# A change to a kernel

A Trainium2 kernel in raw Bass. Each change is traced through the code before it is run; then its result is given, and at the end why.

## The kernel

This version passes the check below. Parts that the changes do not touch are left out, as marked.

~~~python
import concourse.bass as bass
from concourse import mybir
from contextlib import ExitStack
T = 625
D = 1024
EDGES = 10000
EXPERTS = 8
TOP = 4
P = 128
KC = D // P
TT = 125
NT = T // TT
HT = 314
TP = 2 * HT
EC = EDGES // TT
GROUPS = (32, 32, 16)
CAP = 344
SLOT_TILES = [(0, P), (P, P), (2 * P, CAP - 2 * P)]
RING = 4
OV_SLOTS = P
OV_ROUNDS = -(-(T - CAP) // OV_SLOTS)
OV_ALL = OV_ROUNDS * OV_SLOTS
UNITS_UP = 2 * KC
UNITS_EXPERT = 3 * KC
U_GNN = 0
U_LIN0 = U_GNN + KC
U_SWI1 = U_LIN0 + KC
U_SHA = U_SWI1 + UNITS_UP
U_EXP = U_SHA + UNITS_EXPERT
U_SHB = U_EXP + EXPERTS * UNITS_EXPERT
U_LIN1 = U_SHB + UNITS_EXPERT
U_SWI2 = U_LIN1 + KC
UNITS = U_SWI2 + UNITS_UP
B_LIN0, B_S1A, B_S1B, B_LIN1, B_S2A, B_S2B = range(6)
def build(nc, x, src, dst, gnn_b, biases, gate, stream, out):
    f32 = mybir.dt.float32
    f32r = mybir.dt.float32r
    f16 = mybir.dt.float16
    bf16 = mybir.dt.bfloat16
    i32 = mybir.dt.int32
    u32 = mybir.dt.uint32
    ALU = mybir.AluOpType
    ACT = mybir.ActivationFunctionType
    AX = mybir.AxisListType
    h_rows_dram = nc.dram_tensor("h_rows_dram", (T, D), f32).ap()
    y_dram = nc.dram_tensor("y_dram", (EXPERTS * CAP, D), f32).ap()
    ov_dram = nc.dram_tensor("ov_dram", (EXPERTS * OV_ALL, D), f32).ap()
    x1_dram = nc.dram_tensor("x1_dram", (T, D), f32).ap()
    ctx = ExitStack()
    with ctx:
        def sb(name, shape, dt):
            return ctx.enter_context(nc.sbuf_tensor(name, shape, dt))
        def sem(name):
            return ctx.enter_context(nc.semaphore(name))
# ... lines 55 to 59 left out
        yrow = sb("yrow", [P, 3, D], f32)
        raw = sb("raw", [P, RING, D], f32)
        w_hi = sb("w_hi", [P, RING, D], f32r)
        w_lo = sb("w_lo", [P, RING, D], f32r)
        silu = sb("silu", [P, TP], f32)
        prod = sb("prod", [P, 2, TP], f32)
        ident = sb("ident", [P, P], f32)
        bias = sb("bias", [P, 6, KC], f32)
        stats = sb("stats", [P, NT, KC, 6], f32)
        sums = sb("sums", [P, 3, NT], f32)
        mv = sb("mv", [P, NT, 2], f32)
        rstd = sb("rstd", [P, NT], f32)
        dis = sb("dis", [P, NT], f32)
        brow = sb("brow", [P, NT], f32)
        ones = sb("ones", [P, 2], f32)
        lg = sb("lg", [P, NT, EXPERTS], f32)
        score = sb("score", [P, NT, EXPERTS], f32)
        rank = sb("rank", [P, NT, EXPERTS], f32)
        mask = sb("mask", [P, NT, EXPERTS], f32)
        mask16 = sb("mask16", [P, NT, EXPERTS], f16)
        slot = sb("slot", [P, NT, EXPERTS], f32)
        ykey = sb("ykey", [P, NT, EXPERTS], f32)
        pick = sb("pick", [P, NT, EXPERTS], f32)
        col1 = sb("col1", [P, NT], f32)
        top_row = sb("top_row", [P, TOP, NT], f32)
        top_idx = sb("top_idx", [P, TOP, NT], u32)
        top_w = sb("top_w", [P, TOP, NT], f32)
        used = sb("used", [P, EXPERTS], f32)
        most = sb("most", [P, 1], f32)
        most_i = sb("most_i", [P, 1], i32)
        ov_idx = sb("ov_idx", [P, TOP, NT], u32)
        ov_w = sb("ov_w", [P, TOP, NT], f32)
        tok_id = sb("tok_id", [P, NT], f16)
        slot_tok = sb("slot_tok", [P, EXPERTS * 3], u32)
        now_tok = sb("now_tok", [P, 3], u32)
        acc = ctx.enter_context(nc.psum_tensor("acc", [P, 8, 512], f32))
        TPB = 4
        def hl(t, n, w):
            return [t[:, s, 0:n * w].rearrange("p (k w) -> p k w", w=w) for s in range(2)]
        a_hi, a_lo = hl(act_a, KC, TP)
        b_hi, b_lo = hl(act_b, KC, TP)
        e_hi, e_lo = hl(act_x, KC, CAP)
        g_hi, g_lo = hl(act_b, KC, CAP)
        xs_hi, xs_lo = hl(act_a, NT, D)
        c_hi, c_lo = hl(act_x, NT, TP)
        counts = gath[:, 0:NT * TP].rearrange("p (i w) -> p i w", w=TP)
        grow = gath[:, 0:3 * D].rearrange("p (s d) -> p s d", d=D)
        gate_raw = gath[:, 0:D]
        gate_hi = act_x[:, 0, 0:D]
        gate_lo = act_x[:, 1, 0:D]
        logits_t = gath[0:EXPERTS, D:D + TP]
        yr = yrow[:, :, :].rearrange("p s d -> p (s d)")
        scratch16 = yr.bitcast(bf16)
        OHR = 4
        oh_dst = scratch16[:, 0:OHR * 626].rearrange("p (s w) -> p s w", w=626)
        oh_src = scratch16[:, OHR * 626:OHR * 626 + OHR * HT].rearrange("p (s w) -> p s w", w=HT)
        onehot = yr.bitcast(f16)[:, 0:2 * NT * CAP].rearrange("p (e i c) -> p e i c", e=2, i=NT)
        iota = yr.bitcast(f16)[:, 3776:3776 + TP]
        tri = yr.bitcast(f16)[:, 4416:4416 + TT]
        full16 = yr.bitcast(f16)[:, 4544:4544 + P]
        lower = yr[:, 2336:2336 + 64].rearrange("p (e j) -> p e j", j=EXPERTS)
        cmp_gt = yr[:, 2400:2400 + 320].rearrange("p (i e j) -> p i e j", i=NT, e=EXPERTS)
        cmp_eq = yr[:, 2720:2720 + 320].rearrange("p (i e j) -> p i e j", i=NT, e=EXPERTS)
        pw = prod[:, :, :].rearrange("p s w -> p (s w)")
        dst_f = pw[:, 0:EC]
        src_f = pw[:, EC:2 * EC]
        src_m = pw[:, 2 * EC:3 * EC]
        src_v = pw[:, 3 * EC:4 * EC]
        idx_i = pw[:, 4 * EC:6 * EC].bitcast(i32)
        upper_i = silu[:, 0:HT].bitcast(i32)
        lower_c = silu[:, HT:2 * HT]
        zeros = pw[:, 800:800 + HT // 2].bitcast(bf16)
        gnn_bb = yr[:, 0:D]
        def acc_dense(s):
            return acc[:, 2 * s:2 * s + 2, 0:HT]
        def halves(t):
            return t.rearrange("p (h n) -> p h n", h=2)
        def back_slot(k):
            return grow[0:TT, k, :] if k < 3 else yrow[0:TT, 0, :]
        def sum_slot(i):
            return yrow[0:TT, 1 + i % 2, :]
        def count_bank(g, i):
            return (NT * g + i) % 8
        def ysum(m):
            return rows[:, :, :].rearrange("p i d -> p (i d)")[:, m * TP:(m + 1) * TP]
        raw_loaded = [sem(f"raw_loaded{s}") for s in range(RING)]
        hi_split = sem("hi_split")
        lo_split = sem("lo_split")
        unit_done = sem("unit_done")
        const_ready = sem("const_ready")
        ident_zero = sem("ident_zero")
        tri_set = sem("tri_set")
        idx_loaded = sem("idx_loaded")
        x_loaded = sem("x_loaded")
        small_loaded = sem("small_loaded")
        onehot_ready = sem("onehot_ready")
        onehot_used = sem("onehot_used")
        counts_done = sem("counts_done")
        counts_read = sem("counts_read")
        banks_read = sem("banks_read")
        gnn_b_loaded = sem("gnn_b_loaded")
# ... lines 161 to 190 left out
        dve_chain = sem("dve_chain")
        chain = [dve_chain, 0]
        out_saved = sem("out_saved")
        class Stage:
            def __init__(self, name, base):
                self.base = base
                self.silu = sem(name + "_silu")
                self.prod = sem(name + "_prod")
                self.hi = sem(name + "_hi")
                self.lo = sem(name + "_lo")
# ... lines 201 to 223 left out
        routed = sem("routed")
# ... lines 225 to 249 left out
        OVS = RING - 1
# ... lines 251 to 277 left out
        def fullest(eng):
            eng.wait_ge(routed, 1)
            return eng.value_load(most_i[0:1, 0:1], min_val=0, max_val=T)
        block = ctx.enter_context(nc.Block())
        @block.sync
        def _(sp):
            sp.dma_start(idx_i[0:TT, 0:EC], dst).then_inc(idx_loaded, 16)
            sp.dma_start(idx_i[0:TT, EC:2 * EC], src).then_inc(idx_loaded, 16)
            sp.dma_start(rows[0:TT, :, :], x.rearrange("(i p) d -> p i d", p=TT)).then_inc(x_loaded, 16)
            for s in range(RING):
# ... lines 288 to 296 left out
        def arrived(eng, u, off):
            s = off % RING
            if isinstance(u, int):
                eng.wait_ge(raw_loaded[s], 16 * ((u + off) // RING + 1))
                if u + off >= RING:
                    eng.wait_ge(unit_done, u + off - RING + 1)
            else:
                eng.wait_ge(raw_loaded[s], u * (16 // RING) + 16 * (off // RING + 1))
                eng.wait_ge(unit_done, u + (off - RING + 1))
            return s
        def split_hi(u, off):
            s = arrived(nc.scalar, u, off)
            nc.scalar.activation(w_hi[:, s, :], raw[:, s, :], ACT.Copy).then_inc(hi_split, 1)
        def split_lo(u, off):
            s = arrived(nc.gpsimd, u, off)
            if isinstance(u, int):
                nc.gpsimd.wait_ge(hi_split, u + off + 1)
            else:
                nc.gpsimd.wait_ge(hi_split, u + (off + 1))
            nc.gpsimd.tensor_tensor(w_lo[:, s, :], raw[:, s, :], w_hi[:, s, :].bitcast(f32),
                                    ALU.subtract).then_inc(lo_split, 1)
        @block.gpsimd
        def _(pool):
            pool.iota(iota[:, :], [[1, TP]], base=0, channel_multiplier=0,
                      allow_small_or_imprecise_dtypes=True).then_inc(const_ready, 1)
            pool.iota(tok_id[:, :], [[TT, NT]], base=0, channel_multiplier=1,
                      allow_small_or_imprecise_dtypes=True).then_inc(const_ready, 1)
            pool.memset(zeros[:, :], 0.0).then_inc(const_ready, 1)
            pool.memset(ones[:, :], 1.0).then_inc(const_ready, 1)
            pool.memset(ident[:, :], 0.0).then_inc(ident_zero, 1)
            pool.wait_ge(ident_zero, 1)
            pool.affine_select(out=ident[:, :], in_=ident[:, :], compare_op=ALU.not_equal, fill=1.0, base=0,
# ... lines 329 to 335 left out
            pool.memset(tri[0:TT, :], 1.0).then_inc(tri_set, 1)
            pool.memset(full16[:, :], 1.0).then_inc(tri_set, 1)
            pool.memset(lower[:, :, :], 1.0).then_inc(tri_set, 1)
            pool.wait_ge(tri_set, 3)
# ... lines 340 to 346 left out
            def gather(e):
                pool.tensor_copy(now_tok[:, :], slot_tok[:, bass.ds(3 * e, 3)]).then_inc(now_ready, 1)
                pool.wait_ge(h_saved, 16)
                pool.wait_ge(now_ready, e + 1)
                pool.sem_inc(gather_go, 1)
                for n, (c0, cn) in enumerate(SLOT_TILES):
                    pool.indirect_dma_start(out=grow[0:cn, n, :], out_offset=None, in_=h_rows_dram,
                                            in_offset=bass.IndirectOffsetOnAxis(ap=now_tok[0:cn, n:n + 1], axis=0)
                                            ).then_inc(gathered, 16)
            for j in range(UNITS_EXPERT):
                if j == 12:
                    pool.wait_ge(routed, 1)
                    pool.wait_ge(tok_copied, 1)
                    pool.wait_ge(ln_tp, 2 * NT)
# ... lines 361 to 363 left out
            def save_y(e):
                pool.wait_ge(y_copied, e * KC + KC)
                pool.sem_inc(save_go, 1)
                for n, (c0, cn) in enumerate(SLOT_TILES):
                    pool.dma_start(y_dram[bass.ds(e * CAP + c0, cn), :],
                                   yrow[0:cn, n, :]).then_inc(y_saved, 16)
# ... lines 370 to 383 left out
            with pool.If(fullest(pool) > CAP):
                pool.wait_ge(y_saved, 16 * 3 * EXPERTS)
                pool.wait_ge(xe_tp, EXPERTS * KC)
                pool.iota(ov_iota, [[1, OV_ALL]], base=CAP, channel_multiplier=0,
                          allow_small_or_imprecise_dtypes=True).then_inc(ov_ready, 1)
                with pool.Fori(0, OV_ROUNDS) as c:
                    with pool.Fori(0, EXPERTS) as e:
# ... lines 391 to 428 left out
        def _(act):
# ... lines 430 to 447 left out
            for i in range(NT):
                act.wait_ge(counts_read, i + 1)
                act.activation(c_hi[0:TT, i, :], counts[0:TT, i, :], ACT.Copy).then_inc(counts_hi, 1)
            act.dma_start(gnn_bb[0:TT, :], gnn_b.partition_broadcast(TT)).then_inc(gnn_b_loaded, 16)
            act.wait_ge(deg_done, 1)
# ... lines 453 to 481 left out
            def linear_hi(st, o_hi, b):
                for m in range(KC):
                    split_hi(st.base, m + 3)
                    act.wait_ge(unit_done, st.base + m + 1)
                    act.activation(halves(o_hi[:, m, :]), acc_dense(m % 2), ACT.Identity,
                                   bias=bias[:, b, m:m + 1]).then_inc(st.hi, 1)
            def gated_pair(st, m, o_hi, b, last=False):
                if st.base + 2 * m + 3 < UNITS:
                    split_hi(st.base, 2 * m + 3)
                act.wait_ge(unit_done, st.base + 2 * m + 1)
                if m >= 1:
                    act.wait_ge(st.prod, m)
                kw = {} if b is None else {"bias": bias[:, b, m:m + 1]}
                act.activation(halves(silu[:, :]), acc_dense(0), ACT.Silu, **kw).then_inc(st.silu, 1)
                if st.base + 2 * m + 4 < UNITS:
                    split_hi(st.base, 2 * m + 4)
# ... lines 498 to 512 left out
            def expert_in_hi(e, m):
                act.wait_ge(xe_tp, e * KC + (m + 1))
                act.activation(e_hi[:, m, :], acc[:, TPB + 2 + m % 2, 0:CAP], ACT.Copy).then_inc(xe_hi, 1)
            for m in range(KC):
                split_hi(U_SHA + UNITS_UP, m + 3)
                act.wait_ge(unit_done, U_SHA + UNITS_UP + m + 1)
                if m == 0:
                    act.wait_ge(h_saved, 16)
                act.activation(halves(ysum(m)), acc_dense(m % 2), ACT.Copy).then_inc(sha_y, 1)
                expert_in_hi(0, m)
            def expert(e, nxt):
                base = e * UNITS_EXPERT + U_EXP
                for m in range(KC):
                    split_hi(base, 2 * m + 3)
                    act.wait_ge(unit_done, base + (2 * m + 1))
                    if m >= 1:
                        act.wait_ge(exp.prod, e * KC + m)
                    act.activation(silu[:, 0:CAP], acc[:, 2 * m % 4, 0:CAP], ACT.Silu).then_inc(exp.silu, 1)
                    split_hi(base, 2 * m + 4)
                    act.wait_ge(exp.prod, e * KC + (m + 1))
                    act.activation(g_hi[:, m, :], prod[:, m % 2, 0:CAP], ACT.Copy).then_inc(exp.hi, 1)
                for m in range(KC):
                    split_hi(base, UNITS_UP + m + 3)
                    act.wait_ge(unit_done, base + (UNITS_UP + m + 1))
                    if m >= 2:
                        act.wait_ge(y_tp, e * KC + (m - 1))
                    act.activation(prod[:, m % 2, 0:CAP], acc[:, m % 4, 0:CAP], ACT.Copy).then_inc(yt_copied, 1)
                    if nxt:
                        expert_in_hi(e + 1, m)
# ... lines 542 to 544 left out
            with act.If(fullest(act) > CAP):
                act.wait_ge(y_tp, EXPERTS * KC)
                with act.Fori(0, OV_ROUNDS) as c:
                    with act.Fori(0, EXPERTS) as e:
                        n = c * EXPERTS + e
                        def load_unit(j, count):
                            act.dma_start(ov_raw, stream[bass.ds(e * UNITS_EXPERT + U_EXP + j, 1), :, :]
                                          .rearrange("u p n -> (u p) n")).then_inc(ov_loaded, 16)
                            act.wait_ge(ov_loaded, count * 16 + 16)
                            act.activation(w_hi[:, OVS, :], ov_raw, ACT.Copy).then_inc(ov_hi, 1)
                            act.wait_ge(ov_unit, count + 1)
# ... lines 556 to 560 left out
                        with act.Fori(0, KC) as m:
                            load_unit(m * 2, n * UNITS_EXPERT + m * 2)
                            load_unit(m * 2 + 1, n * UNITS_EXPERT + m * 2 + 1)
                            act.activation(silu[:, 0:OV_SLOTS], acc[:, 0, 0:OV_SLOTS], ACT.Silu).then_inc(ov_silu, 1)
                            act.wait_ge(ov_prod, n * KC + m + 1)
                            act.activation(g_hi[:, bass.ds(m, 1), 0:OV_SLOTS].rearrange("p m t -> p (m t)"),
# ... lines 567 to 592 left out
        def _(dve):
            def link(ins):
                chain[1] += 1
                ins.then_inc(chain[0], 1)
                dve.wait_ge(chain[0], chain[1])
            dve.wait_ge(idx_loaded, 32)
            dve.tensor_copy(dst_f[0:TT, :], idx_i[0:TT, 0:EC])
            link(dve.tensor_copy(src_f[0:TT, :], idx_i[0:TT, EC:2 * EC]))
            link(dve.tensor_scalar(src_v[0:TT, :], src_f[0:TT, :], float(HT), None, ALU.is_ge))
            link(dve.scalar_tensor_tensor(out=src_m[0:TT, :], in0=src_v[0:TT, :], scalar=-float(HT),
                                          in1=src_f[0:TT, :], op0=ALU.mult, op1=ALU.add))
            link(dve.tensor_scalar(src_v[0:TT, :], src_v[0:TT, :], 4095.0, 1.0, ALU.mult, ALU.add))
            dve.wait_ge(const_ready, 6)
            def onehots(j, s):
                dve.tensor_scalar(oh_dst[0:TT, s, 0:T], iota[0:TT, 0:T], dst_f[0:TT, j], None, ALU.is_equal)
                dve.tensor_scalar(oh_src[0:TT, s, :], iota[0:TT, 0:HT], src_m[0:TT, j], src_v[0:TT, j],
                                  ALU.is_equal, ALU.mult).then_inc(onehot_ready, 1)
            def iteration(it):
                for s in range(OHR):
                    if isinstance(it, int):
                        if it >= 1:
                            dve.wait_ge(onehot_used, it * OHR + s + 1 - OHR)
                        onehots(slice(it * OHR + s, it * OHR + s + 1), s)
                    else:
                        dve.wait_ge(onehot_used, it * OHR + (s + 1 - OHR))
                        onehots(bass.ds(it * OHR + s, 1), s)
            def decode(g, i):
                if i == 0:
                    dve.wait_ge(counts_done, g + 1)
                v = acc[0:TT, count_bank(g, i), 0:HT]
                low, high = counts[0:TT, i, 0:HT], counts[0:TT, i, HT:TP]
                link(dve.tensor_scalar(upper_i[0:TT, :], v, 1.0 / 4096, -0.5 + 2.0 ** -13, ALU.mult, ALU.add))
                if g == 0:
                    dve.scalar_tensor_tensor(out=low, in0=upper_i[0:TT, :], scalar=-4096.0, in1=v,
                                             op0=ALU.mult, op1=ALU.add).then_inc(banks_read, 1)
                    link(dve.tensor_copy(high, upper_i[0:TT, :]))
                else:
                    dve.scalar_tensor_tensor(out=lower_c[0:TT, :], in0=upper_i[0:TT, :], scalar=-4096.0,
                                             in1=v, op0=ALU.mult, op1=ALU.add).then_inc(banks_read, 1)
                    dve.wait_ge(banks_read, NT * g + i + 1)
                    dve.tensor_tensor(low, low, lower_c[0:TT, :], ALU.add)
                    link(dve.tensor_tensor(high, high, upper_i[0:TT, :], ALU.add))
                if g == len(GROUPS) - 1:
                    own = counts[0:TT, i, i * TT:(i + 1) * TT]
                    dve.tensor_tensor(own, own, ident[0:TT, 0:TT], ALU.add).then_inc(counts_read, 1)
            iteration(0)
            with dve.Fori(1, GROUPS[0] // OHR) as it:
                iteration(it)
            at = GROUPS[0] // OHR
            for g in range(1, len(GROUPS)):
                iteration(at)
                decode(g - 1, 0)
                decode(g - 1, 1)
                for i in range(2, NT):
                    iteration(at + i - 1)
                    decode(g - 1, i)
                done, at = at + NT - 1, at + GROUPS[g] // OHR
                if g == 1:
                    dve.wait_ge(squares_ready, 1)
                    dve.tensor_scalar(mv[0:TT, :, 1], sums[0:TT, 1, :], 1.0 / D, 1e-5, ALU.mult,
                                      ALU.add).then_inc(var_ready, 1)
                if done < at:
                    with dve.Fori(done, at) as it:
                        iteration(it)
                if g == 1:
                    dve.wait_ge(root_ready, 1)
                    link(dve.reciprocal(rstd[0:TT, :], rstd[0:TT, :]))
                    dve.tensor_tensor(sums[0:TT, 2, :], sums[0:TT, 0, :], rstd[0:TT, :],
                                      ALU.mult).then_inc(shift_ready, 1)
            for i in range(NT):
                decode(len(GROUPS) - 1, i)
            for i in range(NT):
                dve.wait_ge(counts_hi, i + 1)
                dve.tensor_tensor(c_lo[0:TT, i, :], counts[0:TT, i, :], c_hi[0:TT, i, :].bitcast(f32),
                                  ALU.subtract).then_inc(counts_lo, 1)
            dve.wait_ge(deg_root, 1)
# ... lines 669 to 693 left out
            def tp_tokens(pair, i):
                b = TPB + 2 * pair + (i == 4)
                return acc[0:TT, b, (i % 4) * P:(i % 4) * P + P]
            last_stat = [None]
            def block_stats(m):
                dve.wait_ge(gnn_x1, m + 1)
                for i in range(NT):
                    last_stat[0] = dve.bn_stats(stats[0:TT, i, m, :], rows[0:TT, i, m * P:(m + 1) * P])
# ... lines 702 to 714 left out
            link(a)
            dve.tensor_scalar(mv[0:TT, :, 1], mv[0:TT, :, 1], 1e-5, None, ALU.add).then_inc(ln_var, 1)
            dve.wait_ge(ln_root, 1)
            link(dve.reciprocal(rstd[0:TT, :], rstd[0:TT, :]))
            def ln_low(i):
                for q in range(2):
                    dve.wait_ge(ln_hi, 2 * i + q + 1)
                    o = slice(4 * q, 4 * q + 4), slice(i * TT, (i + 1) * TT)
                    dve.tensor_tensor(a_lo[:, o[0], o[1]],
                                      acc[:, TPB + (2 * i + q) % 4, 0:4 * TT].rearrange("p (k t) -> p k t", k=4),
                                      a_hi[:, o[0], o[1]].bitcast(f32), ALU.subtract).then_inc(ln_lo, 1)
            for i in range(NT):
                if i >= 3:
                    dve.wait_ge(ln_tp, 2 * (i - 2))
                dve.tensor_scalar(grow[0:TT, i % 3, :], rows[0:TT, i, :], mv[0:TT, i, 0:1], rstd[0:TT, i:i + 1],
                                  ALU.subtract, ALU.mult).then_inc(ln_rows, 1)
                if i >= 1:
                    ln_low(i - 1)
            ln_low(NT - 1)
            def linear_lo(st, o_hi, o_lo, b):
                for m in range(KC):
                    dve.wait_ge(st.hi, m + 1)
                    dve.scalar_tensor_tensor(out=halves(o_lo[:, m, :]), in0=acc_dense(m % 2),
                                             scalar=bias[:, b, m:m + 1], in1=halves(o_hi[:, m, :].bitcast(f32)),
                                             op0=ALU.add, op1=ALU.subtract).then_inc(st.lo, 1)
            def gated_pair(st, m, o_hi, o_lo, b, tp=None):
                dve.wait_ge(unit_done, st.base + 2 * m + 2)
                dve.wait_ge(st.silu, m + 1)
                if tp is not None and m >= 2:
                    dve.wait_ge(tp, m - 1)
                if b is None:
                    dve.tensor_tensor(halves(prod[:, m % 2, :]), acc_dense(1), halves(silu[:, :]),
                                      ALU.mult).then_inc(st.prod, 1)
                else:
                    dve.scalar_tensor_tensor(out=halves(prod[:, m % 2, :]), in0=acc_dense(1),
                                             scalar=bias[:, b, m:m + 1], in1=halves(silu[:, :]),
                                             op0=ALU.add, op1=ALU.mult).then_inc(st.prod, 1)
                if o_lo is not None:
                    dve.wait_ge(st.hi, m + 1)
# ... lines 754 to 758 left out
            def h_rows(m):
                dve.wait_ge(h_tp, m + 1)
                if m == 0:
                    dve.wait_ge(x1_saved, 16)
                dve.tensor_copy(rows[0:TT, 0:4, m * P:(m + 1) * P],
                                acc[0:TT, TPB + 2 * (m % 2), :].rearrange("p (i d) -> p i d", d=P))
                dve.tensor_copy(rows[0:TT, 4, m * P:(m + 1) * P], tp_tokens(m % 2, 4)).then_inc(h_copied, 1)
# ... lines 766 to 770 left out
            def bc(ap, axis):
                return ap.unsqueeze(axis)
            def route_scores():
# ... lines 774 to 778 left out
                dve.wait_ge(exped, 1)
                link(dve.tensor_reduce(col1[0:TT, :], score[0:TT, :, :], AX.X, ALU.add))
                link(dve.reciprocal(col1[0:TT, :], col1[0:TT, :]))
                link(dve.tensor_tensor(score[0:TT, :, :], score[0:TT, :, :],
                                       col1[0:TT, :].unsqueeze(2).to_broadcast([TT, NT, EXPERTS]), ALU.mult))
                sj = score[0:TT, :, :].unsqueeze(2).to_broadcast([TT, NT, EXPERTS, EXPERTS])
                se = score[0:TT, :, :].unsqueeze(3).to_broadcast([TT, NT, EXPERTS, EXPERTS])
                dve.wait_ge(tri_set, 5)
                dve.tensor_tensor(cmp_gt[0:TT], sj, se, ALU.is_gt)
                link(dve.tensor_tensor(cmp_eq[0:TT], sj, se, ALU.is_equal))
                link(dve.tensor_tensor(cmp_eq[0:TT], cmp_eq[0:TT],
                                       lower[0:TT].unsqueeze(1).to_broadcast([TT, NT, EXPERTS, EXPERTS]), ALU.mult))
                link(dve.tensor_tensor(cmp_gt[0:TT], cmp_gt[0:TT], cmp_eq[0:TT], ALU.add))
                link(dve.tensor_reduce(rank[0:TT, :, :], cmp_gt[0:TT], AX.X, ALU.add))
                dve.tensor_scalar(mask[0:TT, :, :], rank[0:TT, :, :], float(TOP), None, ALU.is_lt)
                dve.tensor_scalar(mask16[0:TT, :, :], rank[0:TT, :, :], float(TOP), None,
                                  ALU.is_lt).then_inc(mask_ready, 1)
            def picks(rows_of, weights_of, to_rows, to_weights):
                for k in range(TOP):
                    for what, to in ((rows_of, to_rows), (weights_of, to_weights)):
                        link(dve.scalar_tensor_tensor(out=pick[0:TT, :, :], in0=rank[0:TT, :, :], scalar=float(k),
                                                      in1=what[0:TT, :, :], op0=ALU.is_equal, op1=ALU.mult))
                        link(dve.tensor_reduce(to[0:TT, k, :], pick[0:TT, :, :], AX.X, ALU.add))
            def route_slots():
                dve.wait_ge(slots_done, 1)
                pos = acc[0:TT, TPB + 1, 0:NT * EXPERTS].rearrange("p (i e) -> p i e", e=EXPERTS)
                tot = acc[0:TT, TPB + 1, NT * EXPERTS:(NT + 1) * EXPERTS]
                link(dve.tensor_reduce(most[0:TT, :], tot, AX.X, ALU.max))
                link(dve.tensor_copy(most_i[0:TT, :], most[0:TT, :]))
                link(dve.scalar_tensor_tensor(out=slot[0:TT, :, :], in0=pos, scalar=1.0, in1=mask[0:TT, :, :],
                                              op0=ALU.add, op1=ALU.mult))
                link(dve.tensor_scalar(slot[0:TT, :, :], slot[0:TT, :, :], -1.0, None, ALU.add))
                link(dve.tensor_tensor(score[0:TT, :, :], score[0:TT, :, :], mask[0:TT, :, :], ALU.mult))
                link(dve.tensor_reduce(col1[0:TT, :], score[0:TT, :, :], AX.X, ALU.add))
                link(dve.reciprocal(col1[0:TT, :], col1[0:TT, :]))
                link(dve.tensor_tensor(score[0:TT, :, :], score[0:TT, :, :],
                                       col1[0:TT, :].unsqueeze(2).to_broadcast([TT, NT, EXPERTS]), ALU.mult))
                link(dve.scalar_tensor_tensor(out=lg[0:TT, :, :], in0=pos, scalar=float(CAP), in1=score[0:TT, :, :],
                                              op0=ALU.is_lt, op1=ALU.mult))
                for e in range(EXPERTS):
                    last = dve.tensor_scalar(ykey[0:TT, :, e], pos[:, :, e], float(CAP - 1), float(e * CAP),
                                             ALU.min, ALU.add)
                link(last)
                picks(ykey, lg, top_row, top_w)
                dve.tensor_copy(top_idx[0:TT, :, :], top_row[0:TT, :, :]).then_inc(routed, 1)
            def slot_onehots(q):
                if q >= 1:
                    dve.wait_ge(tok_done, q)
                for e in range(2):
                    for i in range(NT):
                        last = dve.tensor_scalar(onehot[0:TT, e, i, :], iota[0:TT, 0:CAP],
                                                 slot[0:TT, i, 2 * q + e:2 * q + e + 1], None, ALU.is_equal)
                last.then_inc(oh_ready, 1)
            def token_lists(q):
                dve.wait_ge(tok_done, q + 1)
                for e in range(2):
                    t = acc[:, TPB + 2, 4 * e:4 * e + 3]
                    c = 3 * (2 * q + e)
                    dve.tensor_copy(slot_tok[:, c:c + 2], t[:, 0:2])
                    last = dve.tensor_copy(slot_tok[0:CAP - 2 * P, c + 2:c + 3], t[0:CAP - 2 * P, 2:3])
                last.then_inc(tok_copied, 1)
            for m in range(KC):
                gated_pair(sha, m, b_hi, b_lo, None)
                if m == 0:
                    dve.wait_ge(logits_summed, 1)
                    dve.tensor_copy(halves(logits_t), acc[0:EXPERTS, TPB:TPB + 2, 0:HT]).then_inc(logits_copied, 1)
                if m == 1:
                    route_scores()
# ... lines 847 to 853 left out
            def expert_in_lo(e, m):
                dve.wait_ge(xe_hi, e * KC + (m + 1))
                dve.tensor_tensor(e_lo[:, m, :], acc[:, TPB + 2 + m % 2, 0:CAP], e_hi[:, m, :].bitcast(f32),
                                  ALU.subtract).then_inc(xe_lo, 1)
            for m in range(KC):
                expert_in_lo(0, m)
            def y_rows(e, m):
                dve.wait_ge(y_tp, e * KC + (m + 1))
                b = acc[:, TPB + m % 2, :]
                cn = CAP - 2 * P
                dve.tensor_copy(yrow[:, 0:2, m * P:(m + 1) * P], b[:, 0:2 * P].rearrange("p (s d) -> p s d", d=P))
                dve.tensor_copy(yrow[0:cn, 2, m * P:(m + 1) * P], b[0:cn, 2 * P:3 * P]).then_inc(y_copied, 1)
            def expert(e, nxt, prev=True):
                base = e * UNITS_EXPERT + U_EXP
                for m in range(KC):
                    dve.wait_ge(unit_done, base + (2 * m + 2))
                    dve.wait_ge(exp.silu, e * KC + (m + 1))
                    dve.tensor_tensor(prod[:, m % 2, 0:CAP], acc[:, (2 * m + 1) % 4, 0:CAP], silu[:, 0:CAP],
                                      ALU.mult).then_inc(exp.prod, 1)
                    dve.wait_ge(exp.hi, e * KC + (m + 1))
                    dve.tensor_tensor(g_lo[:, m, :], prod[:, m % 2, 0:CAP], g_hi[:, m, :].bitcast(f32),
                                      ALU.subtract).then_inc(exp.lo, 1)
                if prev:
                    dve.wait_ge(y_saved, e * (16 * 3))
                for m in range(KC):
                    if m >= 1:
                        y_rows(e, m - 1)
                    if nxt:
                        expert_in_lo(e + 1, m)
                y_rows(e, KC - 1)
# ... lines 884 to 887 left out
            def add_back(i):
                for k in range(TOP):
                    dve.wait_ge(back[k], 16 * (i + 1))
                    w = top_w[0:TT, k, i:i + 1]
                    if k == 0:
                        if i >= 2:
                            dve.wait_ge(sum_tp, 2 * (i - 1))
                        dve.tensor_scalar(sum_slot(i), back_slot(k), w, None, ALU.mult).then_inc(back_used, 1)
                    else:
                        dve.wait_ge(back_used, TOP * i + k)
                        dve.scalar_tensor_tensor(out=sum_slot(i), in0=back_slot(k), scalar=w,
                                                 in1=sum_slot(i), op0=ALU.mult,
                                                 op1=ALU.add).then_inc(back_used, 1)
            ys = rows[:, :, :].rearrange("p i d -> p (i d)")[:, 0:KC * TP].rearrange("p (k t) -> p k t", t=TP)
            def add_tile(i):
                for q in range(2):
                    dve.wait_ge(sum_tp, 2 * i + q + 1)
                    add_to_sum(TPB + q, i, q, sum_used)
            def add_to_sum(bank, i, q, done):
                y = ys[:, 4 * q:4 * q + 4, i * TT:(i + 1) * TT]
                return dve.tensor_tensor(y, y, acc[:, bank, 0:4 * TT].rearrange("p (k t) -> p k t", t=TT),
                                         ALU.add).then_inc(done, 1)
            with dve.If(fullest(dve) > CAP):
                main_chain = chain[:]
                chain[:] = [ov_chain, 0]
                dve.wait_ge(ov_ready, 1)
                with dve.Fori(0, OV_ROUNDS) as c:
                    with dve.Fori(0, EXPERTS) as e:
                        n = c * EXPERTS + e
                        def low_part(count):
                            dve.wait_ge(ov_hi, count + 1)
                            dve.tensor_tensor(w_lo[:, OVS, :], ov_raw, w_hi[:, OVS, :].bitcast(f32),
                                              ALU.subtract).then_inc(ov_lo, 1)
# ... lines 921 to 933 left out
                        with dve.Fori(0, KC) as m:
# ... lines 935 to 938 left out
                            dve.tensor_tensor(prod[:, 0, 0:OV_SLOTS], acc[:, 1, 0:OV_SLOTS], silu[:, 0:OV_SLOTS],
                                              ALU.mult).then_inc(ov_prod, 1)
                            dve.wait_ge(ov_ghi, n * KC + m + 1)
                            at = [t[:, bass.ds(m, 1), 0:OV_SLOTS].rearrange("p m t -> p (m t)")
# ... lines 943 to 945 left out
                        with dve.Fori(0, KC) as m:
                            low_part(n * UNITS_EXPERT + m + UNITS_UP)
                            dve.wait_ge(ov_yx, n * KC + m + 1)
                            dve.tensor_copy(ov_out[:, bass.ds(m * P, P)], acc[:, TPB + 3, 0:P]).then_inc(ov_y, 1)
                for e in range(EXPERTS):
                    last = dve.tensor_scalar(ykey[0:TT, :, e], slot[0:TT, :, e], float(-CAP), 0.0, ALU.add, ALU.max)
# ... lines 952 to 959 left out
                for n in range(NT * TOP):
# ... lines 961 to 963 left out
                    if k == 0:
                        dve.tensor_scalar(ov_out[0:TT, :], ov_in[0:TT, :], w, None, ALU.mult).then_inc(ov_used, 1)
                    else:
                        dve.wait_ge(ov_used, n)
                        dve.scalar_tensor_tensor(out=ov_out[0:TT, :], in0=ov_in[0:TT, :], scalar=w,
                                                 in1=ov_out[0:TT, :], op0=ALU.mult, op1=ALU.add).then_inc(ov_used, 1)
                    if k == TOP - 1:
                        for q in range(2):
# ... lines 972 to 981 left out
            for m in range(KC):
                dve.wait_ge(unit_done, U_SHB + UNITS_UP + m + 1)
                if m == 0:
                    dve.wait_ge(sum_used, 2 * NT)
                dve.tensor_tensor(halves(prod[:, m % 2, :]), acc_dense(m % 2), halves(ysum(m)),
                                  ALU.add).then_inc(shb_sum, 1)
                dve.wait_ge(shb_dhi, m + 1)
                dve.tensor_tensor(a_lo[:, m, :], prod[:, m % 2, :], a_hi[:, m, :].bitcast(f32),
                                  ALU.subtract).then_inc(shb_dlo, 1)
            linear_lo(lin1, b_hi, b_lo, B_LIN1)
            def out_rows(m):
                dve.wait_ge(o_tp, m + 1)
                if m == 0:
                    dve.wait_ge(x1_back, 16)
                r = rows[0:TT, 0:4, m * P:(m + 1) * P]
                dve.tensor_tensor(r, acc[0:TT, TPB + 2 * (m % 2), :].rearrange("p (i d) -> p i d", d=P), r, ALU.add)
                r = rows[0:TT, 4, m * P:(m + 1) * P]
                dve.tensor_tensor(r, tp_tokens(m % 2, 4), r, ALU.add).then_inc(o_rows, 1)
            for m in range(KC):
                gated_pair(swi2, m, None, None, B_S2B, o_tp)
# ... lines 1002 to 1005 left out
        def _(pe):
# ... lines 1007 to 1025 left out
            def column_sums(bank, rhs, done):
                for r in range(NT):
                    for i in range(NT):
                        last = pe.matmul(acc[0:TT, bank, r:r + 1], counts[0:TT, i, r * TT:(r + 1) * TT], rhs(i),
                                         start=(i == 0), stop=(i == NT - 1))
                last.then_inc(done, 1)
            pe.wait_ge(counts_read, NT)
            column_sums(0, lambda i: ones[0:TT, 0:1], deg_done)
            pe.wait_ge(dis_ready, 1)
            column_sums(7, lambda i: dis[0:TT, i:i + 1], sums_done)
            def products(outs, hi, lo, x_hi, x_lo, first, last):
                for w, xs_ in ((hi, x_hi), (hi, x_lo), (lo, x_hi)):
                    for h, o in enumerate(outs):
                        ins = pe.matmul(o, w, xs_[h], start=(first and w is hi and xs_ is x_hi),
                                        stop=(last and w is lo))
                return ins
            for m in range(KC):
# ... lines 1043 to 1052 left out
                last.then_inc(z_done, 1)
            def unit(u, off, x_hi, x_lo, banks, width, ready=None):
                s = off % RING
                if isinstance(u, int):
                    pe.wait_ge(hi_split, u + off + 1)
                    pe.wait_ge(lo_split, u + off + 1)
                else:
                    pe.wait_ge(hi_split, u + (off + 1))
                    pe.wait_ge(lo_split, u + (off + 1))
                outs = [acc[:, b, 0:width] for b in banks]
                for k in range(KC):
                    if ready is not None:
                        ready(k)
                    xx = [[t[:, k, h * width:(h + 1) * width] for h in range(len(banks))] for t in (x_hi, x_lo)]
                    last = products(outs, w_hi[:, s, k * P:(k + 1) * P], w_lo[:, s, k * P:(k + 1) * P],
                                    xx[0], xx[1], k == 0, k == KC - 1)
                last.then_inc(unit_done, 1)
            def dense(u, off, x_hi, x_lo, ready=None):
                unit(u, off, x_hi, x_lo, (2 * (off % 2), 2 * (off % 2) + 1), HT, ready)
            def both(hi, lo):
                def ready(k):
                    pe.wait_ge(hi, k + 1)
                    pe.wait_ge(lo, k + 1)
                return ready
            def to_rows(src_t, pair, done):
                for i in range(NT):
                    b = TPB + 2 * pair + (i == 4)
                    last = pe.transpose(acc[0:TT, b, (i % 4) * P:(i % 4) * P + P],
                                        src_t[:, i * TT:(i + 1) * TT], ident[:, :])
                last.then_inc(done, 1)
            def gnn_turn(m):
                pe.wait_ge(gnn_copy, m + 1)
                if m >= 2:
                    pe.wait_ge(gnn_x1, m - 1)
                to_rows(prod[:, m % 2, :], m % 2, gnn_tp)
# ... lines 1088 to 1111 left out
            def linear(st, x_hi, x_lo, first_ready, freed):
                for m in range(KC):
                    if m >= 2:
                        pe.wait_ge(st.lo, m - 1)
                    elif m == 0:
                        freed()
                    dense(st.base, m, x_hi, x_lo, first_ready if m == 0 else None)
            def gated(st, x_hi, x_lo, first_ready, after=None, freed=None):
                for m in range(KC):
                    if m >= 1:
                        pe.wait_ge(st.silu, m)
                    elif freed is not None:
                        freed()
                    dense(st.base, 2 * m, x_hi, x_lo, first_ready if m == 0 else None)
                    if m >= 1:
                        pe.wait_ge(st.prod, m)
                    dense(st.base, 2 * m + 1, x_hi, x_lo)
                    if after is not None:
                        after(m)
# ... lines 1131 to 1134 left out
            def h_turn(m):
                pe.wait_ge(swi1.prod, m + 1)
                if m >= 2:
                    pe.wait_ge(h_copied, m - 1)
                to_rows(prod[:, m % 2, :], m % 2, h_tp)
# ... lines 1140 to 1179 left out
            def expert_in(e, m):
                if isinstance(e, int):
                    if m == 0:
                        pe.wait_ge(gathered, 16 * 3 * (e + 1))
                else:
                    if m == 0:
                        pe.wait_ge(gathered, e * (16 * 3) + 16 * 3)
                if m >= 2:
                    pe.wait_ge(xe_lo, e * KC + (m - 1))
                for n, (c0, cn) in enumerate(SLOT_TILES):
                    last = pe.transpose(acc[:, TPB + 2 + m % 2, c0:c0 + cn], grow[0:cn, n, m * P:(m + 1) * P],
                                        ident[0:cn, 0:cn])
                last.then_inc(xe_tp, 1)
            for m in range(KC):
                if m >= 2:
                    pe.wait_ge(sha_y, m - 1)
                elif m == 0:
                    pe.wait_ge(sha.silu, KC)
                else:
                    pe.wait_ge(sha.prod, KC)
                dense(U_SHA + UNITS_UP, m, b_hi, b_lo, both(sha.hi, sha.lo) if m == 0 else None)
                if m == 0:
                    pe.wait_ge(tok_copied, 4)
                expert_in(0, m)
            def turn_y(e, m):
                pe.wait_ge(yt_copied, e * KC + (m + 1))
                if m >= 2:
                    pe.wait_ge(y_copied, e * KC + (m - 1))
                for n, (c0, cn) in enumerate(SLOT_TILES):
                    last = pe.transpose(acc[0:cn, TPB + m % 2, n * P:(n + 1) * P], prod[:, m % 2, c0:c0 + cn],
                                        ident[:, :])
                last.then_inc(y_tp, 1)
            def expert(e, nxt):
                base = e * UNITS_EXPERT + U_EXP
                def in_ready(k):
                    pe.wait_ge(xe_hi, e * KC + (k + 1))
                    pe.wait_ge(xe_lo, e * KC + (k + 1))
                def hidden_ready(k):
                    pe.wait_ge(exp.hi, e * KC + (k + 1))
                    pe.wait_ge(exp.lo, e * KC + (k + 1))
                for j in range(UNITS_UP):
                    m = j // 2
                    if m >= 2:
                        pe.wait_ge(exp.silu if j % 2 == 0 else exp.prod, e * KC + (m - 1))
                    unit(base, j, e_hi, e_lo, (j % 4,), CAP, in_ready if j == 0 else None)
                for m in range(KC):
                    if m >= 4:
                        pe.wait_ge(yt_copied, e * KC + (m - 3))
                    elif m == 0:
                        pe.wait_ge(exp.silu, e * KC + KC)
                    elif m == 1:
                        pe.wait_ge(exp.prod, e * KC + KC)
                    unit(base, UNITS_UP + m, g_hi, g_lo, (m % 4,), CAP, hidden_ready if m == 0 else None)
                    if m >= 1:
                        turn_y(e, m - 1)
                    if nxt:
                        expert_in(e + 1, m)
                turn_y(e, KC - 1)
            pe.wait_ge(sha_y, KC)
            with pe.Fori(0, EXPERTS - 1) as e:
                expert(e, True)
            expert(EXPERTS - 1, False)
            def shb_extra(m):
                if 2 <= m < NT + 2:
                    i = m - 2
                    pe.wait_ge(back_used, TOP * (i + 1))
                    for q in range(2):
                        if i >= 1:
                            pe.wait_ge(sum_used, 2 * (i - 1) + q + 1)
                        elif q == 0:
                            pe.wait_ge(y_copied, EXPERTS * KC)
                        for k in range(4):
                            last = pe.transpose(acc[:, TPB + q, k * TT:(k + 1) * TT],
                                                sum_slot(i)[:, (4 * q + k) * P:(4 * q + k + 1) * P],
                                                ident[0:TT, 0:TT])
                        last.then_inc(sum_tp, 1)
            with pe.If(fullest(pe) > CAP):
                pe.wait_ge(y_copied, EXPERTS * KC)
                pe.wait_ge(yt_copied, EXPERTS * KC)
                def ov_products(count, bank, x_hi, x_lo):
                    pe.wait_ge(ov_lo, count + 1)
                    for k in range(KC):
                        last = products([acc[:, bank, 0:OV_SLOTS]], w_hi[:, OVS, k * P:(k + 1) * P],
                                        w_lo[:, OVS, k * P:(k + 1) * P], [x_hi[:, k, 0:OV_SLOTS]],
                                        [x_lo[:, k, 0:OV_SLOTS]], k == 0, k == KC - 1)
                    last.then_inc(ov_unit, 1)
                with pe.Fori(0, OV_ROUNDS) as c:
                    with pe.Fori(0, EXPERTS) as e:
                        n = c * EXPERTS + e
                        pe.wait_ge(ov_oh, n + 1)
# ... lines 1270 to 1282 left out
                        with pe.Fori(0, KC) as m:
                            pe.wait_ge(ov_glo, n * KC + KC)
                            ov_products(n * UNITS_EXPERT + m + UNITS_UP, 0, g_hi, g_lo)
                            pe.wait_ge(ov_yt, n * KC + m + 1)
                            pe.transpose(acc[:, TPB + 3, 0:P], prod[:, 1, 0:OV_SLOTS], ident[:, :]).then_inc(ov_yx, 1)
                for i in range(NT):
                    pe.wait_ge(ov_used, TOP * (i + 1))
# ... lines 1290 to 1300 left out
            for m in range(KC):
                if m >= 2:
                    pe.wait_ge(shb_sum, m - 1)
                elif m == 0:
                    pe.wait_ge(shb.silu, KC)
                else:
                    pe.wait_ge(shb.prod, KC)
                dense(U_SHB + UNITS_UP, m, b_hi, b_lo, both(shb.hi, shb.lo) if m == 0 else None)
            linear(lin1, a_hi, a_lo, both(shb_dhi, shb_dlo), lambda: pe.wait_ge(shb_sum, KC - 1))
            def o_turn(m):
                pe.wait_ge(swi2.prod, m + 1)
                if m >= 2:
                    pe.wait_ge(o_rows, m - 1)
                to_rows(prod[:, m % 2, :], m % 2, o_tp)
# ... lines 1315 to 1317 left out
def kernel(**inputs):
# ... lines 1319 to 1321 left out
    def units(w):
        w = np.asarray(w)
        return w.reshape(KC, P, -1, P).transpose(2, 1, 0, 3).reshape(-1, P, D)
    def pairs(a, b):
        return np.stack([units(a), units(b)], axis=1).reshape(-1, P, D)
# ... lines 1327 to 1350 left out
    aps = {n: nc.dram_tensor(n + "_dram", a.shape, mybir.dt.from_np(a.dtype), kind="ExternalInput").ap()
           for n, a in arrays.items()}
    out = nc.dram_tensor("out_dram", (T, D), mybir.dt.float32, kind="ExternalOutput").ap()
# ... lines 1354 to 1357 left out
~~~

## The check

Each version is built for the chip and then run in the instruction-level simulator with its race detector on. The run must end, and the outputs must be finite and agree with the reference within bounds. A version can fail by a data race, a semaphore race, a deadlock, NaN or inf, wrong values, a read of memory that it has not written, or a refusal by the build. The simulator fills memory that was never written with NaN and refuses most reads of bytes that still belong to an earlier tile. The race detector takes semaphore waits and drains, with what follows from them, as order. Queue order serves between TensorE's matmuls and transposes, except in the row-tile case below; on another engine it does not order a compute instruction's write after an earlier compute instruction's read, whatever the distance. It also counts as data races, when nothing orders them, two engines on one PSUM bank and 32-partition quadrant, reads included; two matmuls from different row tiles of one tiling mode into one bank and quadrant; and two Pool instructions in which different Q7 cores both read or both write the same 16 partitions, the cores being counted from each operand's start partition. A wait on an engine's compute instruction covers its earlier compute instructions. Most reads of SBUF or PSUM bytes last written under another tensor's name are refused, padding included.

## Change 1, to the kernel above

~~~diff
--- before.py
+++ after.py
@@ -15,6 +15,7 @@
 EC = EDGES // TT
 GROUPS = (32, 32, 16)
 CAP = 344
+WIDTHS = (CAP - 48, CAP - 32, CAP - 24, CAP - 16, CAP)
 SLOT_TILES = [(0, P), (P, P), (2 * P, CAP - 2 * P)]
 RING = 4
 OV_SLOTS = P
@@ -84,7 +85,7 @@
         top_row = sb("top_row", [P, TOP, NT], f32)
         top_idx = sb("top_idx", [P, TOP, NT], u32)
         top_w = sb("top_w", [P, TOP, NT], f32)
-        used = sb("used", [P, EXPERTS], f32)
+        used_i = sb("used_i", [P, EXPERTS], i32)
         most = sb("most", [P, 1], f32)
         most_i = sb("most_i", [P, 1], i32)
         ov_idx = sb("ov_idx", [P, TOP, NT], u32)
@@ -126,7 +127,7 @@
         src_m = pw[:, 2 * EC:3 * EC]
         src_v = pw[:, 3 * EC:4 * EC]
         idx_i = pw[:, 4 * EC:6 * EC].bitcast(i32)
-        upper_i = silu[:, 0:HT].bitcast(i32)
+        upper_i = [silu[:, 0:HT].bitcast(i32), pw[:, 6 * EC:6 * EC + HT].bitcast(i32)]
         lower_c = silu[:, HT:2 * HT]
         zeros = pw[:, 800:800 + HT // 2].bitcast(bf16)
         gnn_bb = yr[:, 0:D]
@@ -620,21 +621,25 @@
                 if i == 0:
                     dve.wait_ge(counts_done, g + 1)
                 v = acc[0:TT, count_bank(g, i), 0:HT]
+                upper = upper_i[i % 2][0:TT, :]
                 low, high = counts[0:TT, i, 0:HT], counts[0:TT, i, HT:TP]
-                link(dve.tensor_scalar(upper_i[0:TT, :], v, 1.0 / 4096, -0.5 + 2.0 ** -13, ALU.mult, ALU.add))
+                link(dve.tensor_scalar(upper, v, 1.0 / 4096, -0.5 + 2.0 ** -13, ALU.mult, ALU.add))
                 if g == 0:
-                    dve.scalar_tensor_tensor(out=low, in0=upper_i[0:TT, :], scalar=-4096.0, in1=v,
+                    dve.scalar_tensor_tensor(out=low, in0=upper, scalar=-4096.0, in1=v,
                                              op0=ALU.mult, op1=ALU.add).then_inc(banks_read, 1)
-                    link(dve.tensor_copy(high, upper_i[0:TT, :]))
+                    link(dve.tensor_copy(high, upper))
+                    own = counts[0:TT, i, i * TT:(i + 1) * TT]
+                    link(dve.tensor_tensor(own, own, ident[0:TT, 0:TT], ALU.add))
                 else:
-                    dve.scalar_tensor_tensor(out=lower_c[0:TT, :], in0=upper_i[0:TT, :], scalar=-4096.0,
+                    dve.scalar_tensor_tensor(out=lower_c[0:TT, :], in0=upper, scalar=-4096.0,
                                              in1=v, op0=ALU.mult, op1=ALU.add).then_inc(banks_read, 1)
                     dve.wait_ge(banks_read, NT * g + i + 1)
                     dve.tensor_tensor(low, low, lower_c[0:TT, :], ALU.add)
-                    link(dve.tensor_tensor(high, high, upper_i[0:TT, :], ALU.add))
-                if g == len(GROUPS) - 1:
-                    own = counts[0:TT, i, i * TT:(i + 1) * TT]
-                    dve.tensor_tensor(own, own, ident[0:TT, 0:TT], ALU.add).then_inc(counts_read, 1)
+                    last = dve.tensor_tensor(high, high, upper, ALU.add)
+                    if g == len(GROUPS) - 1:
+                        last.then_inc(counts_read, 1)
+                    else:
+                        link(last)
             iteration(0)
             with dve.Fori(1, GROUPS[0] // OHR) as it:
                 iteration(it)
@@ -805,6 +810,7 @@
                 tot = acc[0:TT, TPB + 1, NT * EXPERTS:(NT + 1) * EXPERTS]
                 link(dve.tensor_reduce(most[0:TT, :], tot, AX.X, ALU.max))
                 link(dve.tensor_copy(most_i[0:TT, :], most[0:TT, :]))
+                dve.tensor_copy(used_i[0:TT, :], tot)
                 link(dve.scalar_tensor_tensor(out=slot[0:TT, :, :], in0=pos, scalar=1.0, in1=mask[0:TT, :, :],
                                               op0=ALU.add, op1=ALU.mult))
                 link(dve.tensor_scalar(slot[0:TT, :, :], slot[0:TT, :, :], -1.0, None, ALU.add))
@@ -1209,7 +1215,7 @@
                     last = pe.transpose(acc[0:cn, TPB + m % 2, n * P:(n + 1) * P], prod[:, m % 2, c0:c0 + cn],
                                         ident[:, :])
                 last.then_inc(y_tp, 1)
-            def expert(e, nxt):
+            def expert(e, nxt, width):
                 base = e * UNITS_EXPERT + U_EXP
                 def in_ready(k):
                     pe.wait_ge(xe_hi, e * KC + (k + 1))
@@ -1221,7 +1227,7 @@
                     m = j // 2
                     if m >= 2:
                         pe.wait_ge(exp.silu if j % 2 == 0 else exp.prod, e * KC + (m - 1))
-                    unit(base, j, e_hi, e_lo, (j % 4,), CAP, in_ready if j == 0 else None)
+                    unit(base, j, e_hi, e_lo, (j % 4,), width, in_ready if j == 0 else None)
                 for m in range(KC):
                     if m >= 4:
                         pe.wait_ge(yt_copied, e * KC + (m - 3))
@@ -1229,16 +1235,30 @@
                         pe.wait_ge(exp.silu, e * KC + KC)
                     elif m == 1:
                         pe.wait_ge(exp.prod, e * KC + KC)
-                    unit(base, UNITS_UP + m, g_hi, g_lo, (m % 4,), CAP, hidden_ready if m == 0 else None)
+                    unit(base, UNITS_UP + m, g_hi, g_lo, (m % 4,), width, hidden_ready if m == 0 else None)
                     if m >= 1:
                         turn_y(e, m - 1)
                     if nxt:
                         expert_in(e + 1, m)
                 turn_y(e, KC - 1)
+            def expert_of(e, nxt):
+                tokens = pe.value_load(used_i[0:1, bass.ds(e, 1)], min_val=0, max_val=T)
+                def choose(widths):
+                    if len(widths) == 1:
+                        expert(e, nxt, widths[0])
+                    else:
+                        with pe.If(tokens <= widths[0]):
+                            expert(e, nxt, widths[0])
+                        with pe.Else():
+                            choose(widths[1:])
+                choose(WIDTHS)
             pe.wait_ge(sha_y, KC)
+            for b in range(4):
+                pe.matmul(acc[:, b, 0:CAP], full16[0:TT, :], onehot[0:TT, 0, 0, :], start=True, stop=True)
+            pe.wait_ge(routed, 1)
             with pe.Fori(0, EXPERTS - 1) as e:
-                expert(e, True)
-            expert(EXPERTS - 1, False)
+                expert_of(e, True)
+            expert_of(EXPERTS - 1, False)
             def shb_extra(m):
                 if 2 <= m < NT + 2:
                     i = m - 2
~~~

### Trace

Step 1. The hunks, in order.
- `WIDTHS` is added: 296, 312, 320, 328, 344.
- `used` (f32) becomes `used_i` (i32), same size.
- `upper_i` becomes a pair: the old `silu[:, 0:HT]` and a new `pw[:, 6 * EC:6 * EC + HT]`, which is `prod` bytes.
- `decode` alternates these by `i % 2`. The add of `ident` moves from the last group to group 0, and `counts_read` moves to the last `high` add. The link after that add goes in the last group.
- `route_slots` gains a copy of `tot` into `used_i`.
- PE `expert` takes a `width`. `expert_of` loads the token count and picks a width through `If`/`Else`.
- Four matmuls into banks 0 to 3 and a wait on `routed` precede the expert loop.

Step 2. Does the second `upper_i` buffer overlap live scratch? EC is 80, so it covers pw columns 480 to 793. `src_v` ends at 320, `idx_i` at 480, and `zeros` starts at 800. `pw` has 2 * 628 = 1256 columns. The first access is decode's own write, under the name `prod`. It is free of every printed neighbour. Later `prod` writers follow the counts through `counts_read`, which DVE raises after its last read of `upper`.

Step 3. Does decode in the last group (g = 2) lose an order it needs?
- Trip i = 0: `link(dve.tensor_scalar(upper, ...))` writes buffer 0, then `lower_c` is written, and the wait `banks_read >= 11` covers that write. `low` and `high` are added; the second add reads buffer 0 and is not linked.
- Trip i = 1 writes buffer 1, which nobody is reading. Its link waits on that instruction, and a wait on an engine's compute instruction covers its earlier compute instructions, so both adds of trip 0 are complete. Only then is `lower_c` rewritten.
- Trip i = 2 rewrites buffer 0, whose last reader was covered by trip 1's link.
- Trip i = 4 follows the same pattern.

With a single buffer trip 1 would have raced with trip 0's read; the pair closes that.

Step 4. The last group is entered from g = 1, whose final add is linked, so buffer 0 at g = 2, i = 0 is free although i = 4 also used buffer 0. From g = 0, i = 4 to g = 1, i = 0, the link on the `own` add covers the copy out of `upper`.

Step 5. The `own` add in group 0. For i = 2 it spans columns 250 to 374, across `low` (written by the scalar_tensor_tensor) and `high` (the copy). `link(dve.tensor_copy(high, upper))` covers both writes. The add is itself linked before group 1 reads `low` and `high`. `ident` comes from Pool; DVE passed `const_ready >= 6` before any decode. Four of those increments are printed and the others are in left-out lines, so the exact one for `ident` is not visible. The sum is the same small integers, exact in fp32.

Step 6. `counts_read` now rides on the `high` add. The `low` add is earlier on DVE, so a waiter has both. It still counts five, and ACT's `i + 1` and PE's `NT` still match. DVE's later reads of `counts` wait on `counts_hi`, which follows from it.

Step 7. `used_i`. `dve.tensor_copy(used_i[0:TT, :], tot)` reads PSUM bank 5 and writes SBUF i32, legal for VectorE. `tot` was already read by the `most` reduce, so it is written and ordered by `slots_done`. The copy is not linked, but `routed` is raised later on DVE and covers it. PE runs `pe.wait_ge(routed, 1)` before any `value_load`. Partition 0 and all eight columns are written, and counts are at most 625, within `max_val=T`. No printed line reads the old name `used`.

Step 8. Can the new wait deadlock? PE waited for `tok_copied >= 4` in the shared down loop, and `token_lists` needs the one-hots built from the slots. In the printed definitions `routed` asks for nothing from PE's expert loop; DVE's `route_slots` waits for `slots_done`. The exact call order is left out, but Pool also waits for `routed` before expert gathers, and `expert_in(0, m)` on PE already depended on the gather. So `routed` precedes this point, and the wait adds no cycle.

Step 9. Narrow units leave columns width to 343 of each bank untouched, while ACT and DVE still read `0:CAP`. Who wrote those bytes? Dense units write only 314 columns, so columns 314 to 343 might be NaN. The four new matmuls write `acc[:, b, 0:CAP]` on 128 partitions for b = 0 to 3. Expert up units use `j % 4` and down units `m % 4`, exactly those banks. A later `start` clears bits over the bank, but the Trainium skill's PSUM page says the bytes not written keep their data and stay readable.

Step 10. Are the operands of those matmuls still alive? `onehot` is f16 elements 0 to 3439 of `yrow`; `full16` is 4544 to 4671; `iota`, `tri` and `lower` do not overlap them. `onehot` has 0 or 1 in all CAP columns on 125 partitions, and `tok_copied >= 4` puts its last DVE write behind PE. The next printed `yrow` writer is `y_rows(0, 0)`, which waits for `y_tp`; a PE increment after these matmuls covers their reads. Both operands are f16 with 125 rows at partition 0, and 344 fp32 fit one bank.

Step 11. Do the four matmuls hit a bank being read? `pe.wait_ge(sha_y, KC)` means ACT finished all eight shared down reads, and `sha.prod >= KC` was waited for before down unit 1. Banks 0 to 3 have no reader left. The first readers afterwards wait on `unit_done`, which PE raises behind them.

Step 12. Do stale columns reach the answer? Take tokens = 310: width 312. Silu and product give finite values in columns 312 to 343 of `g_hi`, but the down units read only `0:width`. The down copies carry stale columns to `prod`; `turn_y` transposes them to rows 312 and up of that expert, without mixing slots. A selected token has `pos` below 310, so `top_idx` never names those rows. For tokens above 328 the last width is CAP, and above CAP `ykey` is clipped with zero weight as earlier. Nothing feeds back, so stale values cannot grow to inf.

Step 13. `xx` with one bank takes `t[:, k, 0:width]`; the rows of `e_hi` and `g_hi` keep pitch CAP, so no index shifts. All widths are even. Each branch has the same waits and increments, `unit_done`, `y_tp` and `xe_tp` included, so the counts other engines expect hold whichever branch is taken. For `EXPERTS - 1`, `bass.ds(7, 1)` is a constant slice; the nested `Else` calls stay on PE alone. The Trainium skill does not say how the builder takes a register-indexed load or `pe.Else`.

Step 14. Weighing: no printed line yields a fault. The riskiest new access is the read of columns beyond `width`, closed by the four matmuls with `acc[:, b, 0:CAP]`. Next is the unlinked last add, closed by the alternating buffer and the following link. The remaining doubt is the builder's handling of the branches and the left-out lines. The forecast is a pass.

Verdict before the run: it passes the check (chance of passing: 83 in 100).

### Result

The version passed the check.

## Why change 1 passed

A near version failed with a data race:

~~~text
RaceCondition: Single-core race (core 0)
WRITE(silu) without proper synchronization with prior op READ(silu) which is DVE instruction #211, but this WRITE is only synchronized with DVE instructions through #210.
Prior Instruction I-2813 : DVE TensorTensor wait:S[banks_read]>=11 out=[dt.float32@gath_set:[[3140, 125], [1, 314]]] in=[dt.float32@gath_set:[[3140, 125], [1, 314]], dt.float32@silu_set+314:[[628, 125], [1, 314]]] op=AluOpType.add 
[cut]
~~~

From that version to this one:

~~~diff
--- before.py
+++ after.py
@@ -128,5 +128,5 @@
         src_v = pw[:, 3 * EC:4 * EC]
         idx_i = pw[:, 4 * EC:6 * EC].bitcast(i32)
-        upper_i = silu[:, 0:2 * HT].rearrange("p (h c) -> p h c", h=2).bitcast(i32)
+        upper_i = [silu[:, 0:HT].bitcast(i32), pw[:, 6 * EC:6 * EC + HT].bitcast(i32)]
         lower_c = silu[:, HT:2 * HT]
         zeros = pw[:, 800:800 + HT // 2].bitcast(bf16)
@@ -622,5 +622,5 @@
                     dve.wait_ge(counts_done, g + 1)
                 v = acc[0:TT, count_bank(g, i), 0:HT]
-                upper = upper_i[0:TT, i % 2, :]
+                upper = upper_i[i % 2][0:TT, :]
                 low, high = counts[0:TT, i, 0:HT], counts[0:TT, i, HT:TP]
                 link(dve.tensor_scalar(upper, v, 1.0 / 4096, -0.5 + 2.0 ** -13, ALU.mult, ALU.add))
~~~

The easiest place to break is `decode` in the last group, where `last.then_inc(counts_read, 1)` replaced the linked add. Nothing then makes DVE wait before the next trip's first write, `link(dve.tensor_scalar(upper, ...))`. The rule, from the check, is that queue order on DVE does not order a write after an earlier read. So that write must stay off the scratch that the previous trip's two adds read: `lower_c` and the other `upper`. The line `upper_i = [silu[:, 0:HT].bitcast(i32), pw[:, 6 * EC:6 * EC + HT].bitcast(i32)]` ensures it. Its second half is columns 480 to 793 of `prod`, clear of `idx_i` (ends at 480) and `zeros` (starts at 800). The next trip's link then covers the earlier adds before `lower_c` is rewritten.

The near version took both halves from `silu[:, 0:2 * HT]`, so half 1 was `lower_c` itself. Its message names the read I-2813, `wait:S[banks_read]>=11` with input `silu_set+314`: 5 * 2 + 0 + 1 = 11, so g = 2, i = 0, `dve.tensor_tensor(low, low, lower_c[0:TT, :], ALU.add)`. The cut message does not name the writer; likely it is trip i = 1's write of `upper`, synchronized only through DVE instruction #210 while the read is #211. In g = 1 `link(last)` covers the same read.

On a chip. No chip run of this version is shown, and a pass in the simulator leaves that open.

The trace in hindsight. Step 3 decided it: with g = 2 it recounted `banks_read >= 11`, saw that trip 0's adds are not linked, and closed the hazard with the second buffer and trip 1's link. Step 2 supplies the other half, that the new bytes are free of `src_v`, `idx_i` and `zeros`; it did not spell out that they also avoid `lower_c`, the overlap that broke the near version. The pass settles, for the checker, the doubts of step 5 (the unseen increment for `ident`), step 8 (left-out call order) and step 13 (register-indexed load and `pe.Else`), all of which rested on left-out lines or builder behaviour. Which width branches ran is not shown, so steps 9 and 12 rest on the code for widths that may be not run.

To carry over. When a change drops the wait at the end of a loop trip on the Vector engine and relies on alternating scratch, check the next trip's first write against every buffer the unwaited instructions still read, including other names on the same bytes.
